# A change to a kernel

A Trainium2 kernel in raw Bass. Each change is traced through the code before it is run; then its result is given, and at the end why.

## The inputs

From the reference program:

~~~python
kernel_name = 'mk_recurrent_d1_jaxref_r8_0c49fc'
~~~

The reference program's inputs, by name, type and shape:

~~~text
L0_attn_x: float32 [2, 512, 512]
L0_attn_wq_a: float32 [192, 512]
L0_attn_q_norm_w: float32 [192]
L0_attn_wq_b: float32 [6144, 192]
L0_attn_wkv_a: float32 [128, 512]
L0_attn_kv_norm_w: float32 [64]
L0_attn_wkv_b: float32 [8192, 64]
L0_attn_wo: float32 [512, 4096]
L0_ffn_W_base: float32 [512, 512]
L0_ffn_b_base: float32 [512]
L0_ffn_W_router: float32 [8, 512]
L0_ffn_lora_A: float32 [8, 16, 512]
L0_ffn_lora_B: float32 [8, 512, 16]
~~~

## The kernel

This version passes the check below. Parts that the changes do not touch are left out, as marked.

~~~python
import concourse.bass as bass
from concourse import mybir
from contextlib import ExitStack
f32 = mybir.dt.float32
f32r = mybir.dt.float32r
f16 = mybir.dt.float16
bf16 = mybir.dt.bfloat16
u32 = mybir.dt.uint32
ALU = mybir.AluOpType
ACT = mybir.ActivationFunctionType
AX = mybir.AxisListType
P = 128
B, S, D = 2, 512, 512
NT = B * S // P
KD = D // P
NH, NOPE, ROPE, VD = 32, 128, 64, 128
QL, KL = 192, 64
NE, R = 8, 16
EPS_LN, EPS_RMS = 1e-5, 1e-6
LORA_SCALE = 32.0 / 16.0
NQ = S // P
HP = 2
NP = NH // HP
GP = 2
NI = NP // GP
UPI = GP * B * HP
NU = NI * UPI
SPI = UPI * NQ
NN = NU * NQ
OPI = GP * B
NO = NI * OPI
C1 = QL + KL + ROPE + NE * R + NE
cQ, cC, cK, cH, cL = 0, QL, QL + KL, QL + KL + ROPE, QL + KL + ROPE + NE * R
PS = 1024.0
MASKED = -1e37
CONSTS = 13
SWAP = [i ^ 1 for i in range(32)]
wQ = 0
wR = wQ + HP * 256
wK = wR + 2 * HP * ROPE
WAF = wK + HP * KL
wV = 0
wO = wV + HP * KL
WMF = wO + HP * D
def fillers(it, s):
    pair, uu, qt = it * GP + s // 16, (s % 16) // 4, s % 4
    out = []
    if qt == 0 and UPI * it + s // 4 + 2 < NU:
        out.append(("q", UPI * it + s // 4 + 2))
    if uu == 0 and qt == 1 and pair + 1 < NP:
        out.append(("A", pair + 1))
    if s % 8 == 3 and OPI * it + s // 8 >= 1:
        out.append(("OT", OPI * it + s // 8 - 1))
    if s in (2, 3) and it == 0:
        out.append(("HT", s - 2))
    if s in OUT_STEPS:
        out.append(("out", NT * (it - 1) + OUT_STEPS.index(s)) if it else ("ffn", OUT_STEPS.index(s)))
    if s in M_STEPS:
        out.append(("M", GP * it + M_STEPS.index(s)))
    return out
OUT_STEPS = [5, 6, 9, 10, 13, 14, 15, 18]
M_STEPS = [22, 26]
START = [("A", 0), ("q", 0), ("q", 1)]
DRAIN = [("OT", NO - 1)] + [("out", NT * (NI - 1) + t) for t in range(NT)]
RING = {}
for _item in START + [i for it in range(NI) for s in range(SPI) for i in fillers(it, s)] + DRAIN:
    RING[_item] = len(RING)
RPI = sum(len(fillers(1, s)) for s in range(SPI))
def W(it, value, rate):
    return value if isinstance(it, int) else it * rate + (value - rate)
def attention_kernel(nc, x, w1, wb, lbt, wp, qw, kvw, bb, cosq, sinq, cosk, sink, identd, maskd, identbd,
                     iotad, out):
    ctx = ExitStack()
    with ctx:
        def sb(name, shape, dt=f32):
            return ctx.enter_context(nc.sbuf_tensor(name, shape, dt))
        def sem(name):
            return ctx.enter_context(nc.semaphore(name))
        bank = [ctx.enter_context(nc.psum_tensor(f"bank{i}", [P, 512], f32)) for i in range(8)]
# ... lines 80 to 83 left out
        CQ = sb("CQ", [P, S])
        SQ = sb("SQ", [P, S])
        CK = sb("CK", [P, NQ, ROPE])
        SK = sb("SK", [P, NQ, ROPE])
# ... lines 88 to 99 left out
        WA = [Wbuf[:, i * WAF:(i + 1) * WAF] for i in range(2)]
        WM = [Wbuf[:, 2 * WAF + i * WMF:2 * WAF + (i + 1) * WMF] for i in range(2)]
        with ExitStack() as early:
            wbh, wbl = (early.enter_context(nc.sbuf_tensor(n, [P, KD, D], f32r)) for n in ("wbh", "wbl"))
# ... lines 104 to 109 left out
        QWl = [sb(f"QWl{i}", [P, 2, HP, P], f32r) for i in range(2)]
        q32 = [sb(f"q32_{i}", [P, S]) for i in range(2)]
        qs = [sb(f"qs{i}", [P, S]) for i in range(2)]
        nmax = sb("nmax", [P, 8])
        sums = sb("sums", [P, 4, NQ * HP])
        rinv = sb("rinv", [P, 2, NQ * HP])
        s_x = [sem(f"x{t}") for t in range(NT)]
        s_const, s_w1d, s_wbd = sem("constants_loaded"), sem("w1_loaded"), sem("wb_loaded")
        s_wa = [sem(f"query_weights{i}_loaded") for i in range(2)]
        s_wm = [sem(f"merge_weights{i}_loaded") for i in range(2)]
        s_wh, s_wl = sem("weights_high"), sem("weights_low")
        s_dv, s_sq = sem("vector_chain"), sem("sqrt_done")
        s_rms = sem("rms_done")
        s_varq = sem("variance_ready")
        s_xn, s_xt, s_xh, s_xl = sem("xn_ready"), sem("xT_psum"), sem("xT_high"), sem("xT_low")
        s_pr, s_prc = sem("proj_psum"), sem("proj_copied")
        s_id, s_cf, s_qn, s_qd, s_kc, s_ch = (sem("identity_loaded"), sem("latents_normed"), sem("qn_ready"),
                                              sem("qn_doubled"), sem("kc_ready"), sem("latents_high"))
        s_ms = sem("mean_squares_ready")
        s_qk, s_qkh, s_qkl = sem("kcqn_psum"), sem("kcqn_high"), sem("kcqn_low")
        s_pool = sem("gpsimd_chain")
        s_ed, s_ex = sem("router_gap_ready"), sem("router_exp")
        s_hw, s_wt = sem("lora_hidden_ready"), sem("expert_weights_ready")
        s_sig, s_g = sem("sigmoid_ready"), sem("gate_ready")
        s_full, s_drained = sem("filler_psum"), sem("filler_drained")
        s_hi = sem("filler_high")
        s_wrh, s_wr = sem("rope_weights_high"), sem("rope_weights_split")
        s_qv, s_qa, s_qh, s_ql = sem("q_sin"), sem("q_roped"), sem("q_high"), sem("q_low")
        s_S, s_max, s_exp = sem("scores"), sem("row_max"), sem("row_exp")
        s_T, s_ph, s_pl = sem("probsT"), sem("probsT_high"), sem("probsT_low")
        s_PV, s_ri, s_o = sem("latent_out"), sem("row_sums_inverted"), sem("latent_out_normed")
        s_acc, s_acc0 = sem("acc_added"), sem("acc_zeroed")
        s_fin, s_fm, s_fx, s_xr, s_out = (sem("attn_out_final"), sem("gated"), sem("residual_added"),
                                          sem("x_reloaded"), sem("stored"))
        def unit_of(n):
            return n // NQ
        start_ctx = ExitStack()
        def st(name, shape, dt=f32):
            return start_ctx.enter_context(nc.sbuf_tensor(name, shape, dt))
# ... lines 149 to 175 left out
        osb = [sb(f"osb{i}", [P, NQ, P]) for i in range(2)]
        OTh, OTl = sb("OTh", [P, GP, B * S], f32r), sb("OTl", [P, GP, B * S], f32r)
        Mh, Ml = sb("Mh", [P, GP, D], f32r), sb("Ml", [P, GP, D], f32r)
        block = ctx.enter_context(nc.Block())
        x_t = x.rearrange("b (q p) d -> p (b q) d", p=P)
# ... lines 181 to 183 left out
        def _(sp):
            for t in range(NT):
                if t >= 4:
                    sp.wait_ge(s_xn, t - 3)
                sp.dma_start(xin[t % 4][:, :], x_t[:, t, :]).then_inc(s_x[t], 16)
                if t == 1:
                    sp.dma_start(w1raw, w1).then_inc(s_w1d, 16)
                if t == 3:
                    sp.dma_start(wbraw, wb).then_inc(s_wbd, 16)
            def load(it, p, pair, which):
                if which == 0:
                    sp.dma_start(WA[p % 2], wp[pair, :, 0:WAF]).then_inc(s_wa[p % 2], 16)
                else:
                    sp.dma_start(WM[p % 2], wp[pair, :, WAF:WAF + WMF]).then_inc(s_wm[p % 2], 16)
            sp.wait_ge(s_wl, 1)
            load(0, 0, 0, 0)
            load(0, 1, 1, 0)
            sp.wait_ge(s_wl, 2)
            load(0, 0, 0, 1)
            load(0, 1, 1, 1)
            sp.wait_ge(s_drained, RING["A", 0] + 1)
            sp.wait_ge(s_wr, 1)
            load(0, 2, 2, 0)
            def loads(it, k):
                for j in range(GP):
                    p = GP * k + j + 1
                    if p + 2 < NP:
                        nxt = p + 2 if isinstance(it, int) else sp.snap(it * GP + (j + 3))
                        sp.wait_ge(s_drained, W(it, RING["A", p] + 1, RPI))
                        sp.wait_ge(s_wr, W(it, p + 1, GP))
                        load(it, p, nxt, 0)
                for j in range(GP):
                    p = GP * k + j
                    if p + 2 < NP:
                        nxt = p + 2 if isinstance(it, int) else sp.snap(it * GP + (j + 2))
                        sp.wait_ge(s_drained, W(it, RING["M", p] + 1, RPI))
                        load(it, p, nxt, 1)
            loads(0, 0)
            with sp.Fori(1, NI - 2) as i:
                loads(i, 1)
            loads(NI - 2, NI - 2)
            loads(NI - 1, NI - 1)
            sp.wait_ge(s_drained, RING["M", NP - 1] + 1)
            sp.dma_start(Wbuf[:, :].rearrange("p (t d) -> p t d", t=NT), x_t).then_inc(s_xr, 16)
            for t in range(NT):
                sp.wait_ge(s_fx, t + 1)
                sp.dma_start(out_t[:, t, :], acc[:, t, :]).then_inc(s_out, 16)
            sp.wait_ge(s_out, 16 * NT)
        @block.tensor
        def _(pe):
            pe.wait_ge(s_id, 16)
            three = ((0, 0), (0, 1), (1, 0))
            def x_transposes(t):
                pe.wait_ge(s_xn, t + 1)
                if t >= 2:
                    pe.wait_ge(s_xl, t - 1)
                for k in range(KD):
                    mm = pe.transpose(bank[t % 2][:, k * P:(k + 1) * P], xn[t % 2][:, k * P:(k + 1) * P], ident[:, :])
                mm.then_inc(s_xt, 1)
# ... lines 243 to 255 left out
            def key_query_transposes(t):
                if t % NQ == 0:
                    b = t // NQ
                    pe.wait_ge(s_kc, b + 1)
                    pe.wait_ge(s_qn, b + 1)
                    pe.wait_ge(s_qd, b + 1)
                if t >= 2:
                    pe.wait_ge(s_qkl, t - 1)
                for j, src in enumerate((kc[:, t, :], qn[:, t, 0:P], qn[:, t, P:2 * P])):
                    mm = pe.transpose(bank[4 + t % 2][:, j * P:(j + 1) * P], src, ident[:, :])
                mm.then_inc(s_qk, 1)
            x_transposes(0)
            for t in range(NT):
                if t + 1 < NT:
                    x_transposes(t + 1)
                project(t)
            def ring_slot(it, item):
                r = RING[item]
                if r >= 2:
                    pe.wait_ge(s_drained, W(it, r - 1, RPI))
                return rBank[r % 2]
            def absorb(it, p):
                dst = ring_slot(it, ("A", p))
                pe.wait_ge(s_wa[p % 2], W(it, 16 * (p // 2 + 1), 16 * GP // 2))
                w = WA[p % 2]
                for c in range(2):
                    for h in range(HP):
                        o = (c * HP + h) * KL
                        mm = pe.matmul(dst[:, o:o + KL], w[:, wQ + h * 256 + c * P:wQ + h * 256 + (c + 1) * P],
                                       w[:, wK + h * KL:wK + (h + 1) * KL], start=True, stop=True)
                mm.then_inc(s_full, 1)
            def query(it, u):
                p, b, h = u // 4, (u // 2) % 2, u % 2
                dst = ring_slot(it, ("q", u))
                if u % 4 == 0:
                    pe.wait_ge(s_drained, W(it, RING["A", p] + 1, RPI))
                    pe.wait_ge(s_wr, W(it, p + 1, GP))
                h_, l_ = QWh[p % 2], QWl[p % 2]
                cols = slice(b * S, (b + 1) * S)
                work = ((h_, 0, R1), (h_, 0, R2), (l_, 0, R1), (h_, 1, R3), (l_, 1, R3))
                for n, (w, c, r) in enumerate(work):
                    mm = pe.matmul(dst[:, :], w[:, c, h, :], r[:, cols], start=(n == 0), stop=(n == 4))
                mm.then_inc(s_full, 1)
            def merge(it, p):
                dst = ring_slot(it, ("M", p))
                pe.wait_ge(s_wm[p % 2], W(it, 16 * (p // 2 + 1), 16 * GP // 2))
                w = WM[p % 2]
                for h in range(HP):
                    mm = pe.matmul(dst[h * KL:(h + 1) * KL, :], w[:, wV + h * KL:wV + (h + 1) * KL],
                                   w[:, wO + h * D:wO + (h + 1) * D], start=True, stop=True)
                mm.then_inc(s_full, 1)
            def out_transposes(it, ob):
                dst = ring_slot(it, ("OT", ob))
                pe.wait_ge(s_o, W(it, ob + 1, OPI))
                for q in range(NQ):
                    mm = pe.transpose(dst[:, q * P:(q + 1) * P], osb[ob % 2][:, q, :], ident[:, :])
                mm.then_inc(s_full, 1)
            def out_project(it, ot):
                g, t = ot // NT, ot % NT
                dst = ring_slot(it, ("out", ot))
                if t == 0:
                    pe.wait_ge(s_drained, W(it, RING["OT", OPI * (g + 1) - 1] + 1, RPI))
                n = 0
                for j in range(GP):
                    for a, b in three:
                        mm = pe.matmul(dst[:, :], (OTh, OTl)[a][:, j, t * P:(t + 1) * P], (Mh, Ml)[b][:, j, :],
                                       start=(n == 0), stop=(n == 3 * GP - 1))
                        n += 1
                mm.then_inc(s_full, 1)
            def lora_transposes(it, g):
                dst = ring_slot(it, ("HT", g))
                pe.wait_ge(s_hw, 1)
                for j in range(4):
                    mm = pe.transpose(dst[:, j * P:(j + 1) * P], hw[:, 4 * g + j, :], ident[:, :])
                mm.then_inc(s_full, 1)
            def linear(it, t):
                dst = ring_slot(it, ("ffn", t))
                if t == 0:
                    pe.wait_ge(s_wl, 2)
                    pe.wait_ge(s_drained, RING["HT", 1] + 1)
                n, tok = 0, slice(t * P, (t + 1) * P)
                for k in range(KD):
                    for a, b in three:
                        pe.matmul(dst[:, :], (xTh, xTl)[a][:, k, tok], (wbh, wbl)[b][:, k, :],
                                  start=(n == 0), stop=False)
                        n += 1
                pe.matmul(dst[:, :], hwT[:, t, :], lbT[:, :], start=False, stop=True).then_inc(s_full, 1)
            fill = {"HT": lora_transposes, "ffn": linear, "A": absorb, "q": query, "M": merge, "OT": out_transposes, "out": out_project}
            def scores(it, n):
                u, qt = unit_of(n), n % NQ
                b = (u // 2) % 2
                if qt == 0:
                    pe.wait_ge(s_ql, W(it, u + 1, UPI))
                w = (qt + 1) * P
                dst = sBank[n % 2]
                for m, (a, k) in enumerate(((qh, kTh), (qh, kTl), (ql, kTh))):
                    pe.matmul(dst[:, 0:w], a[u % 4][:, qt * P:(qt + 1) * P], k[:, b * S:b * S + w],
                              start=(m == 0), stop=False)
                pe.matmul(dst[:, w - P:w], identb[:, :], mask[:, :], start=False, stop=True).then_inc(s_S, 1)
            def transposes(it, n):
                pe.wait_ge(s_exp, W(it, n + 1, SPI))
                if n >= 2:
                    pe.wait_ge(s_pl, W(it, n - 1, SPI))
                for k in range(n % NQ + 1):
                    mm = pe.transpose(tBank[n % 2][:, k * P:(k + 1) * P], Pr[n % 4][:, k * P:(k + 1) * P], ident[:, :])
                mm.then_inc(s_T, 1)
            def times_latents(it, n):
                u, qt = unit_of(n), n % NQ
                b, h, ob = (u // 2) % 2, u % 2, u // 2
                pe.wait_ge(s_pl, W(it, n + 1, SPI))
                if h == 0 and qt == 0 and ob >= 2:
                    pe.wait_ge(s_o, W(it, ob - 1, OPI))
                dst = oBank[ob % 2][:, (qt * HP + h) * KL:(qt * HP + h + 1) * KL]
                m, last = 0, 3 * (qt + 1) - 1
# ... lines 370 to 375 left out
            for t in range(NQ):
                key_query_transposes(t)
            for kind, i in START:
                fill[kind](0, i)
            for t in range(NQ, NT):
                key_query_transposes(t)
            def step(it, k, s):
                n = SPI * k + s
                transposes(it, n)
                if n + 2 < NN:
                    scores(it, n + 2)
                for kind, i in fillers(k, s):
                    fill[kind](it, i)
                if n >= 2:
                    times_latents(it, n - 2)
# ... lines 391 to 407 left out
        def _(act):
            pairs = ((ident, identd), (identb, identbd), (mask, maskd), (CQ, cosq), (SQ, sinq), (CK, cosk),
                     (SK, sink), (iota, iotad), (lbT, lbt))
            for dst, src in pairs:
                act.dma_start(dst[:], src).then_inc(s_id if dst is ident else s_const, 16)
            act.dma_start(qwb[:, :], qw.partition_broadcast(P)).then_inc(s_const, 16)
            act.dma_start(kvwb[:, :], kvw.partition_broadcast(P)).then_inc(s_const, 16)
# ... lines 415 to 417 left out
            def high_x(t):
                act.wait_ge(s_xt, t + 1)
                act.activation(xTh[:, :, t * P:(t + 1) * P], bank[t % 2][:, :].rearrange("p (k t) -> p k t", k=KD),
                               ACT.Copy).then_inc(s_xh, 1)
            def copy_projection(t):
                act.wait_ge(s_pr, t + 1)
                act.activation(pr[:, t, :], bank[2 + t % 2][:, 0:C1], ACT.Copy).then_inc(s_prc, 1)
            def root(t):
                act.wait_ge(s_varq, t + 1)
                act.activation(rstd[:, t:t + 1], mv[:, t, 1:2], ACT.Sqrt).then_inc(s_sq, 1)
            root(0)
            act.wait_ge(s_w1d, 16)
            act.activation(w1h[:, :, :], w1raw, ACT.Copy).then_inc(s_wh, 1)
            root(1)
            high_x(0)
            act.wait_ge(s_wbd, 16)
            act.activation(wbh[:, :, :], wbraw, ACT.Copy).then_inc(s_wh, 1)
            def copies(b):
                ts = slice(b * NQ, (b + 1) * NQ)
                act.wait_ge(s_cf, b + 1)
                act.activation(ch[:, ts, :], cf[:, ts, :], ACT.Copy).then_inc(s_ch, 1)
                act.wait_ge(s_qn, b + 1)
                act.activation(qn[:, ts, QL:256], qn[:, ts, P:QL], ACT.Copy).then_inc(s_qd, 1)
            for t in range(NT):
                if t + 2 < NT:
# ... lines 443 to 453 left out
            def high_kq(t):
                act.wait_ge(s_qk, t + 1)
                src = bank[4 + t % 2]
                for j, dst in enumerate((kTh, R1, R3)):
                    c = act.activation(dst[:, t * P:(t + 1) * P], src[:, j * P:(j + 1) * P], ACT.Copy)
                c.then_inc(s_qkh, 1)
            def high(it, item):
                kind, i = item
                r = RING[item]
                src = rBank[r % 2]
                if kind == "A":
                    act.wait_ge(s_full, W(it, r + 1, RPI))
                    act.activation(QWh[i % 2][:, :, :, 0:KL], src[:, 0:4 * KL].rearrange("p (c h k) -> p c h k", c=2, h=2),
                                   ACT.Copy).then_inc(s_hi, 1)
                    act.activation(QWh[i % 2][:, :, :, KL:P],
                                   WA[i % 2][:, wR:wR + 4 * ROPE].rearrange("p (c h k) -> p c h k", c=2, h=2),
                                   ACT.Copy).then_inc(s_wrh, 1)
                if kind == "M":
                    act.wait_ge(s_full, W(it, r + 1, RPI))
                    act.activation(Mh[:, i % GP, :], src[:, :], ACT.Identity, scale=kvs[:, 0:1]).then_inc(s_hi, 1)
                if kind == "OT":
                    act.wait_ge(s_full, W(it, r + 1, RPI))
                    act.activation(OTh[:, (i // B) % GP, (i % B) * S:(i % B + 1) * S], src[:, :], ACT.Copy).then_inc(s_hi, 1)
            def high_query(it, u):
                act.wait_ge(s_qa, W(it, u + 1, UPI))
                if u >= 4:
                    act.wait_ge(s_S, W(it, NQ * (u - 3), SPI))
                act.activation(qh[u % 4][:, :], q32[u % 2][:, :], ACT.Copy).then_inc(s_qh, 1)
            def exps(it, n):
                u, qt = unit_of(n), n % NQ
                w = (qt + 1) * P
                act.wait_ge(s_max, W(it, n + 1, SPI))
                act.activation(Pr[n % 4][:, 0:w], sBank[n % 2][:, 0:w], ACT.Exp, bias=nmax[:, n % 8:n % 8 + 1],
                               scale=1.0, accum_out=sums[:, (u // 2) % 4, qt * HP + u % 2:qt * HP + u % 2 + 1])\
                   .then_inc(s_exp, 1)
            def high_probs(it, n):
                w = (n % NQ + 1) * P
                act.wait_ge(s_T, W(it, n + 1, SPI))
                if n >= 4:
                    act.wait_ge(s_PV, W(it, n - 3, SPI))
                act.activation(Ph[n % 4][:, 0:w], tBank[n % 2][:, 0:w], ACT.Copy, scale=PS).then_inc(s_ph, 1)
            for t in range(NQ):
                high_kq(t)
            high(0, ("A", 0))
            copies(1)
            high_query(0, 0)
            for t in range(NQ, NT):
                high_kq(t)
            high_query(0, 1)
            act.wait_ge(s_ed, 1)
            act.activation(eg[:, :], gap[:, :], ACT.Exp).then_inc(s_ex, 1)
            def step(it, k, s):
                n = SPI * k + s
                high_probs(it, n)
                if n + 2 < NN:
                    exps(it, n + 2)
                for item in fillers(k, s):
                    high(it, item)
                if s % 4 == 2 and UPI * k + s // 4 + 2 < NU:
                    high_query(it, UPI * k + s // 4 + 2)
            act.wait_ge(s_hw, 1)
            exps(0, 0)
            exps(0, 1)
            for s in range(SPI):
                step(0, 0, s)
            with act.Fori(1, NI - 1) as i:
                for s in range(SPI):
                    step(i, 1, s)
            for s in range(SPI):
                step(NI - 1, NI - 1, s)
            high(0, DRAIN[0])
            for t in range(NT):
                if t >= 4:
# ... lines 527 to 529 left out
        def _(pool):
            chain = [0]
            def link(ins):
                chain[0] += 1
                ins.then_inc(s_pool, 1)
                pool.wait_ge(s_pool, chain[0])
# ... lines 536 to 541 left out
            def rope_weights(it, p):
                pool.wait_ge(s_wrh, W(it, p + 1, GP))
                raw = WA[p % 2][:, wR:wR + 4 * ROPE].rearrange("p (c h k) -> p c h k", c=2, h=2)
                hi, lo = QWh[p % 2][:, :, :, KL:P], QWl[p % 2][:, :, :, KL:P]
                pool.tensor_tensor(lo, raw, hi.bitcast(f32), ALU.subtract).then_inc(s_wr, 1)
            def rope(it, u):
                i = u % 2
                if u >= 1:
                    pool.wait_ge(s_ql, W(it, u, UPI))
                if u % 4 == 3 and u // 4 + 1 < NP or u == 0:
                    pool.wait_ge(s_wr, W(it, (u + 1) // 4 + 1, GP))
                if u == 2:
                    pool.wait_ge(s_hw, 1)
                if u == UPI + 2:
                    pool.wait_ge(s_acc0, 1)
                pool.wait_ge(s_drained, W(it, RING["q", u] + 1, RPI))
                pool.tensor_tensor(qs[i][KL:P, :], qs[i][KL:P, :], SQ[KL:P, :], ALU.mult).then_inc(s_qv, 1)
                pool.wait_ge(s_qv, W(it, u + 1, UPI))
                pool.tensor_tensor(q32[i][KL:P, :], q32[i][KL:P, :], qs[i][KL:P, :], ALU.add).then_inc(s_qa, 1)
                pool.wait_ge(s_qh, W(it, u + 1, UPI))
                pool.tensor_tensor(ql[u % 4][:, :], q32[i][:, :], qh[u % 4][:, :].bitcast(f32), ALU.subtract)\
                    .then_inc(s_ql, 1)
            def keys(b):
                ts = slice(b * NQ, (b + 1) * NQ)
                pool.wait_ge(s_prc, (b + 1) * NQ)
# ... lines 567 to 569 left out
                te = t2[:, ts, :].rearrange("p t (j a) -> p t j a", a=2)
                pool.tensor_tensor(kc[:, ts, KL:], xk, CK[:, :, :], ALU.mult)
                pool.tensor_tensor(te[:, :, :, 0], xe[:, :, :, 1], se[:, :, :, 0], ALU.mult)
                link(pool.tensor_tensor(te[:, :, :, 1], xe[:, :, :, 0], se[:, :, :, 1], ALU.mult))
                pool.tensor_tensor(kc[:, ts, KL:], kc[:, ts, KL:], t2[:, ts, :], ALU.add)
                pool.wait_ge(s_cf, b + 1)
                pool.tensor_tensor(kc[:, ts, 0:KL], cf[:, ts, :], kvw_s[:, :].unsqueeze(1).to_broadcast([P, NQ, KL]),
                                   ALU.mult).then_inc(s_kc, 1)
                pool.wait_ge(s_ch, b + 1)
                link(pool.tensor_tensor(cl[:, ts, :], cf[:, ts, :], ch[:, ts, :], ALU.subtract))
            pool.wait_ge(s_const, 16 * CONSTS)
            link(pool.tensor_scalar(kvw_s[:, :], kvwb[:, :], float(NOPE + ROPE) ** -0.5, 1.0, ALU.mult, ALU.mult))
            keys(0)
            keys(1)
# ... lines 584 to 587 left out
            pool.tensor_tensor(hw[:, :, :].rearrange("p t (e r) -> p (t e) r", e=NE),
                               pr[:, :, cH:cH + NE * R].rearrange("p t (e r) -> p t e r", e=NE),
                               oh[:, 0, :, :].unsqueeze(3).to_broadcast([P, NT, NE, R]), ALU.mult).then_inc(s_hw, 1)
            def step(it, k, s):
                for kind, i in fillers(k, s):
                    if kind == "A":
                        rope_weights(it, i)
                    if kind == "q":
                        rope(it, i)
            for s in range(SPI):
                step(0, 0, s)
            pool.wait_ge(s_full, RING["ffn", NT - 1] + 1)
            pool.memset(acc[:, :, :], 0.0).then_inc(s_acc0, 1)
            with pool.Fori(1, NI - 1) as i:
# ... lines 602 to 605 left out
            for t in range(NT):
                pool.wait_ge(s_sig, t + 1)
                pool.tensor_tensor(gate[:, t, :], gate[:, t, :], Pr[t % 4][:, :], ALU.mult).then_inc(s_g, 1)
            for t in range(NT):
                if t == 0:
# ... lines 611 to 614 left out
        def _(dve):
            chain = [0]
            def link(ins):
                chain[0] += 1
                ins.then_inc(s_dv, 1)
                dve.wait_ge(s_dv, chain[0])
            def variance(t):
                dve.wait_ge(s_x[t], 16)
                link(dve.bn_stats(stats[:, t, :], xin[t % 4][:, :]))
                link(dve.bn_aggr(mv[:, t, :], stats[:, t, :]))
                dve.tensor_scalar(mv[:, t, 1:2], mv[:, t, 1:2], EPS_LN, None, ALU.add).then_inc(s_varq, 1)
            def normalise(t):
                dve.wait_ge(s_sq, t + 1)
                link(dve.reciprocal(rstd[:, t:t + 1], rstd[:, t:t + 1]))
                if t >= 2:
                    dve.wait_ge(s_xt, t - 1)
                dve.tensor_scalar(xn[t % 2][:, :], xin[t % 4][:, :], mv[:, t, 0:1], rstd[:, t:t + 1],
                                  ALU.subtract, ALU.mult).then_inc(s_xn, 1)
            def low_x(t):
                dve.wait_ge(s_xh, t + 1)
                tok = slice(t * P, (t + 1) * P)
                dve.tensor_tensor(xTl[:, :, tok], bank[t % 2][:, :].rearrange("p (k t) -> p k t", k=KD),
                                  xTh[:, :, tok].bitcast(f32), ALU.subtract).then_inc(s_xl, 1)
            def squares(t):
                dve.wait_ge(s_prc, t + 1)
                dve.tensor_tensor_reduce(qn[:, t, 0:QL], pr[:, t, cQ:cQ + QL], pr[:, t, cQ:cQ + QL], 1.0 / QL, EPS_RMS,
                                         ALU.mult, ALU.add, ms[:, t, 0:1])
                ins = dve.tensor_tensor_reduce(cf[:, t, :], pr[:, t, cC:cC + KL], pr[:, t, cC:cC + KL], 1.0 / KL, EPS_RMS,
                                               ALU.mult, ALU.add, ms[:, t, 1:2])
                if t % NQ == NQ - 1:
                    ins.then_inc(s_ms, 1)
            def latents(b):
                ts = slice(b * NQ, (b + 1) * NQ)
                dve.wait_ge(s_rms, b + 1)
                link(dve.reciprocal(ms[:, ts, :], ms[:, ts, :]))
                for t in range(b * NQ, (b + 1) * NQ):
                    ins = dve.tensor_scalar(cf[:, t, :], pr[:, t, cC:cC + KL], ms[:, t, 1:2], None, ALU.mult)
                ins.then_inc(s_cf, 1)
                for t in range(b * NQ, (b + 1) * NQ):
                    ins = dve.scalar_tensor_tensor(out=qn[:, t, 0:QL], in0=pr[:, t, cQ:cQ + QL], scalar=ms[:, t, 0:1],
                                                   in1=qwb[:, :], op0=ALU.mult, op1=ALU.mult)
                ins.then_inc(s_qn, 1)
# ... lines 657 to 662 left out
            for t in range(NT):
# ... lines 664 to 670 left out
                if t == 0:
                    dve.wait_ge(s_const, 16 * CONSTS)
                    dve.tensor_scalar(kvs[:, :], kvcol[:, :], 1.0 / PS, None, ALU.mult)
                if t == NT - 3:
                    latents(0)
            def low_kq(t):
                dve.wait_ge(s_qkh, t + 1)
                src = bank[4 + t % 2]
                c = slice(t * P, (t + 1) * P)
                dve.tensor_tensor(kTl[:, c], src[:, 0:P], kTh[:, c].bitcast(f32), ALU.subtract)
                dve.tensor_tensor(R2[:, c], src[:, P:2 * P], R1[:, c].bitcast(f32), ALU.subtract)
                dve.tensor_tensor(R3[KL:P, c], src[KL:P, 2 * P:3 * P], R3[KL:P, c].bitcast(f32), ALU.subtract)\
                   .then_inc(s_qkl, 1)
            def drain(it, item):
                kind, i = item
                r = RING[item]
                src = rBank[r % 2]
                if kind == "A":
                    dve.wait_ge(s_hi, W(it, HI[item] + 1, HPI))
                    dst = QWh[i % 2][:, :, :, 0:KL]
                    dve.tensor_tensor(QWl[i % 2][:, :, :, 0:KL], src[:, 0:4 * KL].rearrange("p (c h k) -> p c h k", c=2, h=2),
                                      dst.bitcast(f32), ALU.subtract).then_inc(s_drained, 1)
                if kind == "M":
                    dve.wait_ge(s_hi, W(it, HI[item] + 1, HPI))
                    dve.scalar_tensor_tensor(out=Ml[:, i % GP, :], in0=src[:, :], scalar=kvs[:, 0:1],
                                             in1=Mh[:, i % GP, :].bitcast(f32), op0=ALU.mult, op1=ALU.subtract)\
                       .then_inc(s_drained, 1)
                if kind == "OT":
                    dve.wait_ge(s_hi, W(it, HI[item] + 1, HPI))
                    j, c = (i // B) % GP, slice((i % B) * S, (i % B + 1) * S)
                    dve.tensor_tensor(OTl[:, j, c], src[:, :], OTh[:, j, c].bitcast(f32), ALU.subtract)\
                       .then_inc(s_drained, 1)
                if kind == "q":
                    dve.wait_ge(s_full, W(it, r + 1, RPI))
                    if i >= 2:
                        dve.wait_ge(s_ql, W(it, i - 1, UPI))
                    dve.tensor_tensor(q32[i % 2][:, :], src[:, :], CQ[:, :], ALU.mult)
                    dve.stream_shuffle(qs[i % 2][KL:P, :], src[KL:P, :], SWAP).then_inc(s_drained, 1)
                if kind == "HT":
                    dve.wait_ge(s_full, r + 1)
                    dve.tensor_copy(hwT[:, 4 * i:4 * i + 4, :], src[:, :].rearrange("p (t c) -> p t c", t=4))\
                       .then_inc(s_drained, 1)
                if kind == "ffn":
                    dve.wait_ge(s_full, r + 1)
                    dve.tensor_tensor(gate[:, i, :], src[:, :], bbb[:, :], ALU.add).then_inc(s_drained, 1)
                if kind == "out":
                    t = i % NT
                    dve.wait_ge(s_full, W(it, r + 1, RPI))
                    if i == 0 or not isinstance(it, int):
                        dve.wait_ge(s_acc0, 1)
                    ins = dve.tensor_tensor(acc[:, t, :], acc[:, t, :], src[:, :], ALU.add)
                    ins.then_inc(s_drained, 1)
                    if i >= NT * (NI - 1):
                        dve.wait_ge(s_drained, r + 1)
                        dve.wait_ge(s_g, t + 1)
                        dve.tensor_tensor(acc[:, t, :], acc[:, t, :], gate[:, t, :], ALU.mult).then_inc(s_fm, 1)
            for t in range(NQ):
                low_kq(t)
            drain(0, START[0])
            latents(1)
            for item in START[1:]:
                drain(0, item)
            for t in range(NQ, NT):
                low_kq(t)
# ... lines 735 to 745 left out
            dve.wait_ge(s_ex, 1)
            link(dve.tensor_scalar(p12[:, 1, :], eg[:, :], 1.0, 1.0 / LORA_SCALE, ALU.add, ALU.mult))
            link(dve.reciprocal(p12[:, 0, :], p12[:, 1, :]))
            link(dve.tensor_tensor(p12[:, 1, :], eg[:, :], p12[:, 0, :], ALU.mult))
            for j in range(2):
                ins = dve.tensor_tensor(oh[:, j, :, :], oh[:, j, :, :],
                                        p12[:, j, :].unsqueeze(2).to_broadcast([P, NT, NE]), ALU.mult)
            link(ins)
            dve.tensor_tensor(oh[:, 0, :, :], oh[:, 0, :, :], oh[:, 1, :, :], ALU.add).then_inc(s_wt, 1)
            def row_max(it, n):
                w = (n % NQ + 1) * P
                dve.wait_ge(s_S, W(it, n + 1, SPI))
                dve.tensor_reduce(nmax[:, n % 8:n % 8 + 1], sBank[n % 2][:, 0:w], AX.X, ALU.max, negate=True)\
                   .then_inc(s_max, 1)
            def low_probs(it, n):
                w = (n % NQ + 1) * P
                dve.wait_ge(s_ph, W(it, n + 1, SPI))
                dve.scalar_tensor_tensor(out=Pl[n % 4][:, 0:w], in0=tBank[n % 2][:, 0:w], scalar=PS,
                                         in1=Ph[n % 4][:, 0:w], op0=ALU.mult, op1=ALU.subtract).then_inc(s_pl, 1)
            def normalise_block(it, ob):
                dve.wait_ge(s_PV, W(it, NQ * HP * (ob + 1), SPI))
                dve.reciprocal(rinv[:, ob % 2, :], sums[:, ob % 4, :]).then_inc(s_ri, 1)
                dve.wait_ge(s_ri, W(it, ob + 1, OPI))
                dve.tensor_tensor(osb[ob % 2][:, :, :].rearrange("p q (h c) -> p (q h) c", h=HP),
                                  oBank[ob % 2][:, :].rearrange("p (m c) -> p m c", c=KL),
                                  rinv[:, ob % 2, :].unsqueeze(2).to_broadcast([P, NQ * HP, KL]), ALU.mult)\
                   .then_inc(s_o, 1)
            def step(it, k, s):
                n = SPI * k + s
                if n + 2 < NN:
                    row_max(it, n + 2)
                low_probs(it, n)
                if s % 8 == 2 and n > 8:
                    normalise_block(it, OPI * k + s // 8 - 1)
                for item in fillers(k, s):
                    drain(it, item)
            row_max(0, 0)
            row_max(0, 1)
            for s in range(SPI):
                step(0, 0, s)
            with dve.Fori(1, NI - 1) as i:
                for s in range(SPI):
                    step(i, 1, s)
            for s in range(SPI):
                step(NI - 1, NI - 1, s)
            normalise_block(0, NO - 1)
            for item in DRAIN:
                drain(0, item)
HI = {}
for _item in RING:
    if _item[0] in ("A", "M", "OT"):
        HI[_item] = len(HI)
HPI = 2 * GP + OPI
_OUTS = [((B, S, D), "float32")]
def _tables():
# ... lines 801 to 812 left out
    return cosq, sinq, cosk, sink, np.eye(P, dtype=np.float32), mask, np.tile(np.arange(NE, dtype=np.float32), (P, 1))
def kernel(**inputs):
# ... lines 815 to 819 left out
    def by_rows(w):
        return w.reshape(KD, P, -1).transpose(1, 0, 2)
# ... lines 822 to 840 left out
    for name, v in zip(names, arrays_in):
        v = np.ascontiguousarray(v)
        arrays[f"in_{name}"] = v
        args.append(nc.dram_tensor(f"in_{name}", v.shape, mybir.dt.from_np(v.dtype), kind="ExternalInput").ap())
    args.append(nc.dram_tensor("out_0", _OUTS[0][0], f32, kind="ExternalOutput").ap())
# ... lines 846 to 849 left out
~~~

## The check

Each version is built for the chip and then run in the instruction-level simulator with its race detector on. The run must end, and the outputs must be finite and agree with the reference within bounds. A version can fail by a data race, a semaphore race, a deadlock, NaN or inf, wrong values, a read of memory that it has not written, or a refusal by the build. The simulator fills memory that was never written with NaN and refuses most reads of bytes that still belong to an earlier tile.

## Change 1, to the kernel above

~~~diff
--- before.py
+++ after.py
@@ -34,7 +34,6 @@
 PS = 1024.0
 MASKED = -1e37
 CONSTS = 13
-SWAP = [i ^ 1 for i in range(32)]
 wQ = 0
 wR = wQ + HP * 256
 wK = wR + 2 * HP * ROPE
@@ -49,7 +48,7 @@
         out.append(("q", UPI * it + s // 4 + 2))
     if uu == 0 and qt == 1 and pair + 1 < NP:
         out.append(("A", pair + 1))
-    if s % 8 == 3 and OPI * it + s // 8 >= 1:
+    if s % 8 == 5 and OPI * it + s // 8 >= 1:
         out.append(("OT", OPI * it + s // 8 - 1))
     if s in (2, 3) and it == 0:
         out.append(("HT", s - 2))
@@ -58,14 +57,18 @@
     if s in M_STEPS:
         out.append(("M", GP * it + M_STEPS.index(s)))
     return out
-OUT_STEPS = [5, 6, 9, 10, 13, 14, 15, 18]
+OUT_STEPS = [6, 7, 10, 11, 14, 15, 18, 19]
 M_STEPS = [22, 26]
+LAG_A, LAG_D = 1, 1
 START = [("A", 0), ("q", 0), ("q", 1)]
 DRAIN = [("OT", NO - 1)] + [("out", NT * (NI - 1) + t) for t in range(NT)]
 RING = {}
 for _item in START + [i for it in range(NI) for s in range(SPI) for i in fillers(it, s)] + DRAIN:
     RING[_item] = len(RING)
+ORDER = list(RING)
+DR = {_item: _n + 1 for _n, _item in enumerate(i for i in ORDER if i[0] != "q")}
 RPI = sum(len(fillers(1, s)) for s in range(SPI))
+DPI = RPI - UPI
 def W(it, value, rate):
     return value if isinstance(it, int) else it * rate + (value - rate)
 def attention_kernel(nc, x, w1, wb, lbt, wp, qw, kvw, bb, cosq, sinq, cosk, sink, identd, maskd, identbd,
@@ -134,7 +137,8 @@
         s_full, s_drained = sem("filler_psum"), sem("filler_drained")
         s_hi = sem("filler_high")
         s_wrh, s_wr = sem("rope_weights_high"), sem("rope_weights_split")
-        s_qv, s_qa, s_qh, s_ql = sem("q_sin"), sem("q_roped"), sem("q_high"), sem("q_low")
+        s_sw = [sem(f"q_swapped{i}") for i in range(2)]
+        s_qc, s_qv, s_qa, s_qh, s_ql = sem("q_copied"), sem("q_sin"), sem("q_roped"), sem("q_high"), sem("q_low")
         s_S, s_max, s_exp = sem("scores"), sem("row_max"), sem("row_exp")
         s_T, s_ph, s_pl = sem("probsT"), sem("probsT_high"), sem("probsT_low")
         s_PV, s_ri, s_o = sem("latent_out"), sem("row_sums_inverted"), sem("latent_out_normed")
@@ -201,29 +205,35 @@
             sp.wait_ge(s_wl, 2)
             load(0, 0, 0, 1)
             load(0, 1, 1, 1)
-            sp.wait_ge(s_drained, RING["A", 0] + 1)
+            sp.wait_ge(s_drained, DR["A", 0])
             sp.wait_ge(s_wr, 1)
             load(0, 2, 2, 0)
-            def loads(it, k):
-                for j in range(GP):
-                    p = GP * k + j + 1
-                    if p + 2 < NP:
-                        nxt = p + 2 if isinstance(it, int) else sp.snap(it * GP + (j + 3))
-                        sp.wait_ge(s_drained, W(it, RING["A", p] + 1, RPI))
-                        sp.wait_ge(s_wr, W(it, p + 1, GP))
-                        load(it, p, nxt, 0)
-                for j in range(GP):
-                    p = GP * k + j
-                    if p + 2 < NP:
-                        nxt = p + 2 if isinstance(it, int) else sp.snap(it * GP + (j + 2))
-                        sp.wait_ge(s_drained, W(it, RING["M", p] + 1, RPI))
-                        load(it, p, nxt, 1)
-            loads(0, 0)
+            def swap(it, u):
+                i = u % 2
+                sp.wait_ge(s_qc, W(it, u + 1, UPI))
+                sp.dma_start(qs[i][KL:P:2, :], q32[i][KL + 1:P:2, :]).then_inc(s_sw[i], 16)
+                sp.dma_start(qs[i][KL + 1:P:2, :], q32[i][KL:P:2, :]).then_inc(s_sw[i], 16)
+            def step(it, k, s):
+                for kind, p in fillers(k, s):
+                    if kind == "q":
+                        swap(it, p)
+                    if kind in ("A", "M") and p + 2 < NP:
+                        sp.wait_ge(s_drained, W(it, DR[kind, p], DPI))
+                        if kind == "A":
+                            sp.wait_ge(s_wr, W(it, p + 1, GP))
+                        nxt = p + 2 if isinstance(it, int) else sp.snap(it * GP + (p + 2 - GP * k))
+                        load(it, p, nxt, 0 if kind == "A" else 1)
+            swap(0, 0)
+            swap(0, 1)
+            for s in range(SPI):
+                step(0, 0, s)
             with sp.Fori(1, NI - 2) as i:
-                loads(i, 1)
-            loads(NI - 2, NI - 2)
-            loads(NI - 1, NI - 1)
-            sp.wait_ge(s_drained, RING["M", NP - 1] + 1)
+                for s in range(SPI):
+                    step(i, 1, s)
+            for k in (NI - 2, NI - 1):
+                for s in range(SPI):
+                    step(k, k, s)
+            sp.wait_ge(s_drained, DR["M", NP - 1])
             sp.dma_start(Wbuf[:, :].rearrange("p (t d) -> p t d", t=NT), x_t).then_inc(s_xr, 16)
             for t in range(NT):
                 sp.wait_ge(s_fx, t + 1)
@@ -272,7 +282,11 @@
             def ring_slot(it, item):
                 r = RING[item]
                 if r >= 2:
-                    pe.wait_ge(s_drained, W(it, r - 1, RPI))
+                    kind, i = ORDER[r - 2]
+                    if kind == "q":
+                        pe.wait_ge(s_qc, W(it, i + 1, UPI))
+                    else:
+                        pe.wait_ge(s_drained, W(it, DR[kind, i], DPI))
                 return rBank[r % 2]
             def absorb(it, p):
                 dst = ring_slot(it, ("A", p))
@@ -288,7 +302,7 @@
                 p, b, h = u // 4, (u // 2) % 2, u % 2
                 dst = ring_slot(it, ("q", u))
                 if u % 4 == 0:
-                    pe.wait_ge(s_drained, W(it, RING["A", p] + 1, RPI))
+                    pe.wait_ge(s_drained, W(it, DR["A", p], DPI))
                     pe.wait_ge(s_wr, W(it, p + 1, GP))
                 h_, l_ = QWh[p % 2], QWl[p % 2]
                 cols = slice(b * S, (b + 1) * S)
@@ -314,7 +328,7 @@
                 g, t = ot // NT, ot % NT
                 dst = ring_slot(it, ("out", ot))
                 if t == 0:
-                    pe.wait_ge(s_drained, W(it, RING["OT", OPI * (g + 1) - 1] + 1, RPI))
+                    pe.wait_ge(s_drained, W(it, DR["OT", OPI * (g + 1) - 1], DPI))
                 n = 0
                 for j in range(GP):
                     for a, b in three:
@@ -332,7 +346,7 @@
                 dst = ring_slot(it, ("ffn", t))
                 if t == 0:
                     pe.wait_ge(s_wl, 2)
-                    pe.wait_ge(s_drained, RING["HT", 1] + 1)
+                    pe.wait_ge(s_drained, DR["HT", 1])
                 n, tok = 0, slice(t * P, (t + 1) * P)
                 for k in range(KD):
                     for a, b in three:
@@ -468,6 +482,11 @@
                     act.activation(QWh[i % 2][:, :, :, KL:P],
                                    WA[i % 2][:, wR:wR + 4 * ROPE].rearrange("p (c h k) -> p c h k", c=2, h=2),
                                    ACT.Copy).then_inc(s_wrh, 1)
+                if kind == "q":
+                    act.wait_ge(s_full, W(it, r + 1, RPI))
+                    if i >= 2:
+                        act.wait_ge(s_ql, W(it, i - 1, UPI))
+                    act.activation(q32[i % 2][:, :], src[:, :], ACT.Copy).then_inc(s_qc, 1)
                 if kind == "M":
                     act.wait_ge(s_full, W(it, r + 1, RPI))
                     act.activation(Mh[:, i % GP, :], src[:, :], ACT.Identity, scale=kvs[:, 0:1]).then_inc(s_hi, 1)
@@ -496,20 +515,22 @@
                 high_kq(t)
             high(0, ("A", 0))
             copies(1)
+            high(0, ("q", 0))
             high_query(0, 0)
             for t in range(NQ, NT):
                 high_kq(t)
+            high(0, ("q", 1))
             high_query(0, 1)
             act.wait_ge(s_ed, 1)
             act.activation(eg[:, :], gap[:, :], ACT.Exp).then_inc(s_ex, 1)
             def step(it, k, s):
                 n = SPI * k + s
                 high_probs(it, n)
+                for item in fillers(k, s - LAG_A) if s >= LAG_A else ():
+                    high(it, item)
                 if n + 2 < NN:
                     exps(it, n + 2)
-                for item in fillers(k, s):
-                    high(it, item)
-                if s % 4 == 2 and UPI * k + s // 4 + 2 < NU:
+                if s % 4 == 3 and UPI * k + s // 4 + 2 < NU:
                     high_query(it, UPI * k + s // 4 + 2)
             act.wait_ge(s_hw, 1)
             exps(0, 0)
@@ -554,7 +575,9 @@
                     pool.wait_ge(s_hw, 1)
                 if u == UPI + 2:
                     pool.wait_ge(s_acc0, 1)
-                pool.wait_ge(s_drained, W(it, RING["q", u] + 1, RPI))
+                pool.wait_ge(s_qc, W(it, u + 1, UPI))
+                pool.tensor_tensor(q32[i][KL:P, :], q32[i][KL:P, :], CQ[KL:P, :], ALU.mult)
+                pool.wait_ge(s_sw[i], W(it, 32 * (u // 2 + 1), 32 * UPI // 2))
                 pool.tensor_tensor(qs[i][KL:P, :], qs[i][KL:P, :], SQ[KL:P, :], ALU.mult).then_inc(s_qv, 1)
                 pool.wait_ge(s_qv, W(it, u + 1, UPI))
                 pool.tensor_tensor(q32[i][KL:P, :], q32[i][KL:P, :], qs[i][KL:P, :], ALU.add).then_inc(s_qa, 1)
@@ -700,12 +723,6 @@
                     j, c = (i // B) % GP, slice((i % B) * S, (i % B + 1) * S)
                     dve.tensor_tensor(OTl[:, j, c], src[:, :], OTh[:, j, c].bitcast(f32), ALU.subtract)\
                        .then_inc(s_drained, 1)
-                if kind == "q":
-                    dve.wait_ge(s_full, W(it, r + 1, RPI))
-                    if i >= 2:
-                        dve.wait_ge(s_ql, W(it, i - 1, UPI))
-                    dve.tensor_tensor(q32[i % 2][:, :], src[:, :], CQ[:, :], ALU.mult)
-                    dve.stream_shuffle(qs[i % 2][KL:P, :], src[KL:P, :], SWAP).then_inc(s_drained, 1)
                 if kind == "HT":
                     dve.wait_ge(s_full, r + 1)
                     dve.tensor_copy(hwT[:, 4 * i:4 * i + 4, :], src[:, :].rearrange("p (t c) -> p t c", t=4))\
@@ -721,7 +738,7 @@
                     ins = dve.tensor_tensor(acc[:, t, :], acc[:, t, :], src[:, :], ALU.add)
                     ins.then_inc(s_drained, 1)
                     if i >= NT * (NI - 1):
-                        dve.wait_ge(s_drained, r + 1)
+                        dve.wait_ge(s_drained, DR[item])
                         dve.wait_ge(s_g, t + 1)
                         dve.tensor_tensor(acc[:, t, :], acc[:, t, :], gate[:, t, :], ALU.mult).then_inc(s_fm, 1)
             for t in range(NQ):
@@ -774,11 +791,11 @@
                 n = SPI * k + s
                 if n + 2 < NN:
                     row_max(it, n + 2)
+                for item in fillers(k, s - LAG_D) if s >= LAG_D else ():
+                    drain(it, item)
                 low_probs(it, n)
-                if s % 8 == 2 and n > 8:
+                if s % 8 == 3 and n > 8:
                     normalise_block(it, OPI * k + s // 8 - 1)
-                for item in fillers(k, s):
-                    drain(it, item)
             row_max(0, 0)
             row_max(0, 1)
             for s in range(SPI):
~~~

### Trace

1. Hunks in order.
 - Constants: `SWAP` removed; OT moves from s%8==3 to 5; `OUT_STEPS` becomes [6,7,10,11,14,15,18,19]; `LAG_A`, `LAG_D`, `ORDER`, `DR`, `DPI` added.
 - Semaphores `s_sw[0..1]` and `s_qc` added.
 - SP: `loads` replaced by `swap` and `step`; two DMAs from `q32` to `qs`, plus weight loads gated on `DR`.
 - PE: `ring_slot`, `query`, `out_project` and `linear` now wait on `s_qc` or `DR` counts (rBank).
 - ACT: "q" branch copies rBank to `q32`; fillers lag a step and precede `exps`; `high_query` at s%4==3.
 - Pool: multiplies `q32` rows 64..127 by `CQ`, then waits `s_sw[i]`.
 - DVE: "q" branch removed; fillers lag a step; `normalise_block` at s%8==3; final wait uses `DR[item]`.

2. Counts. Iteration 1 has q 8, A 2, OT 4, out 8, M 2, so RPI=24 and DPI=16. Without q, `s_drained` is incremented only on DVE, in `ORDER`, so `DR` is its value after each item. Iteration 0 has 3 OT, 2 HT and 8 ffn in place of 4 OT and 8 out, so 25. START gives 3, so the loop starts at r=28. `W(it, v, DPI)` gives v at it=1 and v+16 at it=2. Does `ORDER[r-2]` match in later trips? The tail of iteration 0 is M at 26, q at 28, OT at 29, as in every later one, so the kinds and offsets repeat. 24 is even, so bank parity holds.

3. Does the lag drop a filler? Steps 1..31 take fillers 0..30. At s=31: 31%4=3, 31%8=7, and it is in neither list, so fillers(…,31) is empty. Nothing is lost.

4. Could the lag deadlock? Take step 6 of a loop trip. PE does transposes(6), scores(8), then out waits `DR["OT", OPI*(g+1)-1]`, which is the OT issued at s=5. ACT step 6 does high_probs(6), which needs transposes(6) and `s_PV` from PE step 4, then high(OT). DVE step 6 does row_max(8), already fed by scores(8), then drains OT. PE continues. At step 8, q needs r-2, the out of step 6, drained in DVE step 7 after row_max(9); scores(9) precedes PE step 7's filler. No cycle here. A at 1/17 precedes the q at 8/24 that needs it. For scores, unit m+1 is needed at s=4m+2, and its high_query ran at 4m-1. SP's order is q swaps and loads in filler order; A p=1 waits only for step-1 events, before the swap of s=4. No cycle there either.

5. Is OTh overwritten while out tiles still read it? OT at s=13 is ob=4it: j=0, columns 0..511. Out tiles 0..3, which read those columns, are at 6,7,10,11; `high` waits `s_full` of the later OT. OT at s=21 writes columns 512..1023, after tiles 4..7 at 14,15,18,19. M at 22 comes later too. `normalise_block` for ob=0 at s=11 waits `s_PV` 8, reached at PE step 9, before the OT at 13. This closes.

6. Reuse of `q32[i]` by ACT: `if i >= 2: act.wait_ge(s_ql, W(it, i - 1, UPI))`. For i=2 this waits s_ql>=1, the last Pool reader of unit 0; ACT's own `high_query` of unit 0 precedes that through `s_qh`. The swap DMAs are covered, since Pool waited `s_sw` before `s_ql`. Reuse of `qs[i]` by the DMA for u=2 waits `s_qc` 3, which follows the same s_ql. Closed.

7. `s_sw[i]`: two DMAs at 16 each give 32 per unit of that parity; Pool waits 32*(u//2+1). u=0: 32; u=2: 64; u=8: 160; rate 128 is four units per parity per trip. Only the full total satisfies each wait, and the next pair is issued after s_ql. The Trainium skill warns that DMAs sharing a semaphore can satisfy a partial count, but here the wait is for the sum of both. Closed.

8. Operands. `qs[i][KL:P:2, :]` and `q32[i][KL + 1:P:2, :]` have 32 partitions each, SBUF to SBUF, f32 to f32, with partition stride in dim 0. The Trainium skill's DMA page says the partition comes from dim 0; it names no refusal of a step of two. ACT reading PSUM and writing f32 SBUF is legal; Pool touches SBUF only.

9. Rows 0..63 lose the `CQ` multiply. Whether `CQ` is one there depends on `_tables`, which is left out.

10. Who touches `q32[i][64:128]` between `s_qc` and `s_sw`? Writer of the raw value: `act.activation(q32[i % 2][:, :], src[:, :], ACT.Copy).then_inc(s_qc, 1)`. SP: `sp.wait_ge(s_qc, W(it, u + 1, UPI))`, then `sp.dma_start(qs[i][KL:P:2, :], q32[i][KL + 1:P:2, :])` and the mirror. Pool: `pool.wait_ge(s_qc, W(it, u + 1, UPI))`, then at once `pool.tensor_tensor(q32[i][KL:P, :], q32[i][KL:P, :], CQ[KL:P, :], ALU.mult)`, and only afterwards `pool.wait_ge(s_sw[i], ...)`. Is there anything making the in-place multiply follow the DMA read?

11. Run u=0. After ACT raises s_qc to 1, both SP and Pool may proceed. Pool's preceding waits are s_wr>=1 and s_qc>=1; neither depends on the swap. SP's are DR["A",0]=1, s_wr>=1, s_qc>=1; neither depends on Pool's multiply. The `s_sw[0]` wait of 32 is after the multiply in Pool's program and so cannot hold it back. DMA reads of partitions 65,67,…127 and 64,66,…126 therefore overlap Pool's write to partitions 64..127 with no order. u=1 is the same on q32[1]; u=2 adds only `s_hw` and `s_ql`, u=UPI+2 only `s_acc0`; the last, u=63, has no ordering wait either.

12. Is the multiply harmless to the DMA? No: rotated values need raw neighbour times sine, while a late read gets neighbour times cosine times sine. The DMA's first-byte latency makes the late read likely, so the values would also be wrong. The overlap is between a Pool write and a DMA read of the same SBUF bytes.

13. Remaining places: Pool's multiply and later add on q32 use the same partitions, each served by the same core, with the `s_qv` wait between. DVE's final `DR[item]` equals its own count at that item.

14. Ranking. The unordered Pool write against the DMA read on q32[0] is met at the first query unit, before any attention step, and exists on every schedule. Wrong values would follow from the same fault, later, at the output comparison. No deadlock or count error was found. The forecast is a data race on `q32`.

Verdict before the run: it fails with a data race (chance of passing: 4 in 100).

### Result

The version failed with a data race.

~~~text
RaceCondition: Single-core race (core 0)
WRITE(q32_0) without proper synchronization with prior op READ(q32_0) that updates q_swapped0 to 16, but this WRITE only waited on q_swapped0 >= 0. The prior op is SDMA packets on HWDGE queue of SP (qSPDynamicHW) engines 0,1,2,3,4,5,6,7,8,9,10,11,12,13,14,15 (#15 on engine 0).
Prior Instruction I-76 :  SP DMACopy wait:S[q_copied]>=1 out=[dt.float32@qs0_set+32768:[[1024, 32], [1, 512]]] in=[dt.float32@q32_0_set+33280:[[1024, 32], [1, 512]]] queue=qSPDynamicHW mode=Copy oob_is_err=True cce_op=AluOpType.bypass single_packet=False ant_dge_precooked=False  update:S[q_swapped0]+=16
Current Instruction I-3840 :  PL TensorTensor wait:S[q_copied]>=1 out=[dt.float32@q32_0_set+32768:[[512, 64], [1, 512]]] in=[dt.float32@q32_0_set+32768:[[512, 64], [1, 512]], dt.float32@CQ_set+32768:[[512, 64], [1, 512]]] op=AluOpType.mult 
~~~

## Trying a fix

Steps 10 and 11 found it: I-3840, Pool's in-place `CQ` multiply, waited only on `q_copied` and so on `q_swapped0 >= 0`, while I-76, the first swap DMA, still reads `q32_0`. The repair puts the existing `s_sw[i]` wait, which counts both DMAs, before the multiply.

~~~diff
--- before.py
+++ after.py
@@ -577,6 +577,6 @@
                     pool.wait_ge(s_acc0, 1)
                 pool.wait_ge(s_qc, W(it, u + 1, UPI))
+                pool.wait_ge(s_sw[i], W(it, 32 * (u // 2 + 1), 32 * UPI // 2))
                 pool.tensor_tensor(q32[i][KL:P, :], q32[i][KL:P, :], CQ[KL:P, :], ALU.mult)
-                pool.wait_ge(s_sw[i], W(it, 32 * (u // 2 + 1), 32 * UPI // 2))
                 pool.tensor_tensor(qs[i][KL:P, :], qs[i][KL:P, :], SQ[KL:P, :], ALU.mult).then_inc(s_qv, 1)
                 pool.wait_ge(s_qv, W(it, u + 1, UPI))
~~~

At 32 per unit of a parity, both DMAs have finished reading `q32[i]` before Pool overwrites it, for every unit. Counts stay the same, and the swap waits on nothing that this multiply produces, so no cycle arises. `s_qv` still comes after both multiplies in Pool's order. The main remaining risk is rows 0..63, which no longer meet `CQ`: those are likely ones, but `_tables` is left out. A later fault hidden by this early stop is the other risk. Chance of passing: 82 in 100.

The patched version passed the check.

The run confirms that waiting for both swap DMAs before the multiply removes the race, and that no later fault stops this version in the check; the patched version was not run on a chip. The patch cures the fault. It gives up the overlap of the multiply with the swap, and leaves Pool's `s_qc` wait redundant. The forecast guessed at the left-out `_tables`; the pass fits rows 0..63 of `CQ` being ones, without showing the table.

## Why change 1 failed

The deciding rule is in the code and the message: an in-place write must be ordered, directly or through other waits, after the completion of every earlier reader on another engine or queue. A semaphore that releases reader and writer together orders neither against the other.

Before the change no DMA read `q32`. DVE made both products from `src`, the multiplied `q32` and the shuffled `qs`, and raised `s_drained` after the two, so Pool had no outside reader to wait for.

A chip could be harmed too (not run): the Trainium skill's architecture page calls unsynchronised access to the same memory a real hazard, and its DMA page puts HWDGE's first byte at about 0.6 µs. A late read would likely fetch values already multiplied by cosine.

The trace in hindsight. Steps 10 and 11 decided it, and the message confirms their pair.

Step 2 is false in "as in every later one". The last iteration has no q at 28, because unit 65 is beyond `NU`, which is 64. That iteration is not a loop trip on PE and takes its own entries of `RING` and `ORDER`, so the conclusion of the step stands.

Step 4 is false in "A p=1 waits only for step-1 events". With the lag of one, `high` and `drain` of ("A", 1) run in step 2 of ACT and DVE. The `s_wr` count of 2 comes later still: Pool runs `rope_weights` for p=1 after `rope` of u=2, which waits for `s_qh` 3, raised by `high_query` in ACT step 3. None of these waits for the swap of s=4, so its conclusion stands.

Step 11 is false in "u=1 is the same on `q32[1]`; u=2 adds only `s_hw` and `s_ql`". The `s_ql` wait starts at u=1 (`if u >= 1`), with value 1. It orders nothing against the current unit's swap.

Step 9 rested on the left-out `_tables`. The patched version leaves rows 0..63 unmultiplied too and agrees within bounds. That pass also clears the step-two partition slices of step 8 and the cycles asked about in step 4, for this check.

To carry over. When a change gives a buffer a new reader on another engine or queue, check that the next write to the buffer is ordered after that read, directly or through other waits. The producer's semaphore that released both does not do this. For an engine's write after a DMA's read, a wait for the DMA's full completion count gives that order, directly or through other waits.
